# A change to a kernel

A Trainium2 kernel in raw Bass. Each change is traced through the code before it is run; then its result is given, and at the end why.

## The inputs

From the reference program:

~~~python
kernel_name = 'mk_macaron_d1_jaxref_r8_d07b52'
~~~

The reference program's inputs, by name, type and shape:

~~~text
L0_attn_x: float32 [4, 1024, 128]
L0_attn_w_qkv: float32 [128, 384]
L0_attn_w_proj: float32 [128, 128]
L0_ffn_router_w: float32 [128, 14]
L0_ffn_rms_w: float32 [14, 128]
L0_ffn_w1: float32 [14, 128, 256]
L0_ffn_w2: float32 [14, 256, 128]
L0_ffn_rms_w_s: float32 [2, 128]
L0_ffn_w1_s: float32 [2, 128, 256]
L0_ffn_w2_s: float32 [2, 256, 128]
~~~

## The kernel

This version passes the check below. Parts that the changes do not touch are left out, as marked.

~~~python
import math
from contextlib import ExitStack
import concourse.bass as bass
import numpy as np
from concourse import mybir
from concourse.alu_op_type import AluOpType as ALU
F32 = mybir.dt.float32
BF16 = mybir.dt.bfloat16
U32 = mybir.dt.uint32
I32 = mybir.dt.int32
ACT = mybir.ActivationFunctionType
AXX = mybir.AxisListType.X
P = 128
BATCH, SEQ, D = 4, 1024, 128
HEADS, DH = 16, 8
HID = 256
E_ROUTED, E_SHARED = 14, 2
EXPERTS = E_ROUTED + E_SHARED
LN_EPS, RMS_EPS, GATE_EPS = 1e-5, 1.1920929e-07, 1e-9
TILES = BATCH * SEQ // P
BT = SEQ // P
CT = 4
CHUNK = CT * P
# ... lines 24 to 30 stand in the diff
GC = CHUNKS // GROUPS
TOP_K = 2
RTILES = (TOP_K * GT * P + E_ROUTED * (P - 1)) // P
PAIRS = (RTILES + 1) // 2
RTILES = 2 * PAIRS
RS = 16
UNROLL = 4
LOOPS = (5, 2)
ROUTED = GROUPS * PAIRS
BLOCK = 4
BLOCKS = GT // BLOCK
# ... lines 42 to 46 left out
PARTS = 3
TERMS = PARTS * PARTS * DH
PASS1_ROWS = TERMS + PARTS
PASS2_ROWS = PASS1_ROWS + PARTS
# ... lines 51 to 84 left out
def uses_at(g, s):
    at = []
    if s == 1:
        at.append("o1")
    if s == 7:
        at.append("o0")
    if s == 8:
        at.append("max")
    if g == 0 and 2 <= s <= 5:
        at.append(("att0", "att1", "proj0", "proj1")[s - 2])
    if g == 1 and s in (3, 4, 5, 6, 9, 10, 11):
        at.append({3: "xn0", 4: "xn1", 5: "q0", 6: "q1", 9: "k0", 10: "k1", 11: "v0"}[s])
    if g == 2 and s == 0:
        at.append("v1")
    return at
NEXT_BATCHS = ("xn0", "xn1", "q0", "q1", "k0", "k1", "v0", "v1")
START = [(0, 0, 0, n) for n in (*NEXT_BATCHS, "max")]
USES = [(db, g, s, n) for db, g, s in BODY_STEPS for n in uses_at(g, s)]
USES_LAST = [(db, g, s, n) for db, g, s in LAST_STEPS for n in uses_at(g, s)
             if n not in NEXT_BATCHS and (g, s, n) != (UNITS - 1, 8, "max")]
# ... lines 105 to 116 stand in the diff
NORMED_AT = 16
PROLOGUE_PAIRS = [17, 18, 19, 20, 21, 22]
# ... lines 119 to 125 stand in the diff
EARLY_HEAD = {(2, 9): "T0", (2, 10): "T1L0", (2, 11): "T2L1", (3, 0): "T3L2", (3, 1): "L3"}
EARLY_CHOOSE = {2: (0, 1), 3: (2, 3, 4)}
# ... lines 128 to 134 stand in the diff
POOLS_BATCH = 2
POOLS_CHUNKS = range(POOLS_BATCH * BT // CT, (POOLS_BATCH + 1) * BT // CT)
STATS_AT = [7, 8, 9, 10]
NORM_TILES = BT // len(STATS_AT)
NORMED_IN = [3, 3, 2]
def build(nc, x, x_rows, w_qkv, w_proj, router_w, rms_w, w1, w2, rms_w_s, w1_s, w2_s, alibi, out):
    ctx = ExitStack()
    with ctx:
        def sb(name, shape, dt=F32):
            return ctx.enter_context(nc.sbuf_tensor(name, shape, dt))
        def sem(name):
# ... lines 146 to 169 left out
        xT2 = [sb(f"xT{i}", [P, CHUNK]) for i in range(2)]
        work = sb("work", [P, 2 * RING, CHUNK])
# ... lines 172 to 195 left out
        region_a = sb("region_a", [P, 4, SEQ])
        region_b = sb("region_b", [P, 4, SEQ])
        region_c = sb("region_c", [P, 4, SEQ])
        taken = [0]
        def table(*dims, rows=P):
            at = taken[0]
            taken[0] += int(np.prod(dims))
            assert taken[0] <= 4 * SEQ
            flat = region_a[0:rows, :, :].rearrange("p a n -> p (a n)")[:, at:taken[0]]
# ... lines 205 to 222 left out
        rest = region_b[:, 2, :]
        vst = region_b[:, 3, :].rearrange("p (t d) -> p t d", d=D)
        xh = region_b.rearrange("p a (t d) -> p (a t) d", d=D)
        def xh_tile(t):
            return xh[:, (t + GT) % TILES, :]
        got = [region.rearrange("p a (k t d) -> p (a k t) d", d=D, k=2).rearrange(
            "p (k t) d -> p k t d", k=TOP_K) for region in (region_a, region_c)]
        def got_rows(f, r, k, t):
            if f == 0 and r == 0:
                return xh[:, GT * (1 - t // BT) + BT * k + t % BT, :]
            return got[r][:, k, t, :]
        more_xT = region_a.rearrange("p a n -> p (a n)")[:, taken[0]:taken[0] + 2 * CHUNK]
        assert taken[0] + 2 * CHUNK <= 4 * SEQ
        w12c = [region_c[:, i, :].rearrange("p (a f) -> p a f", a=2) for i in range(UNROLL)]
        qp = sb("qp", [P, PARTS, SEQ], BF16)
        kp_f = sb("kp", [P, PARTS * SEQ // 2])
        kp = kp_f[:, :].bitcast(BF16).rearrange("p (c n) -> p c n", n=SEQ)
        vaug = sb("vaug", [P, BT, HEADS, VW])
        oT = [sb(f"oT{i}", [P, HALF]) for i in range(2)]
        xT = [kp_f[:, 0:CHUNK], kp_f[:, CHUNK:2 * CHUNK], more_xT[:, 0:CHUNK], more_xT[:, CHUNK:2 * CHUNK],
              xT2[0][:, :], xT2[1][:, :], oT[0][:, :], oT[1][:, :]]
        late_rows = region_c[:, :, :].rearrange("p a n -> p (a n)").bitcast(BF16).rearrange(
            "p (a h n) -> p a h n", a=2, h=GH)[0:PASS2_ROWS]
        qs = [sb(f"qs{g}", [PASS2_ROWS, GH, SEQ], BF16) for g in range(UNITS - 1)] + [late_rows[:, 0]]
        ks = [sb(f"ks{g}", [PASS2_ROWS, GH, SEQ], BF16) for g in range(UNITS - 1)] + [late_rows[:, 1]]
        ONES_ROWS = 16 * 2 * (UNITS - 1)
        pT = [[work[:, 4 * i + 2 * j:4 * i + 2 * j + 2, :] for j in range(2)] for i in range(2)]
        nmax = [sb(f"nmax{i}", [P, GH, BT]) for i in range(2)]
        nmax1 = sb("nmax_late_keys", [P, GH, 4])
        mrest = sb("mrest", [GH * BT, P])
        mp = sb("mp", [GH * BT, PARTS, P], BF16)
        rden = sb("rden", [P, 4, GH])
        al = region_c[:, 0, :]
        al_rest = vaug[:, :, :, :].rearrange("p t h c -> p (t h c)")[:, 0:SEQ]
        ap = qp
        sorted_x = [nc.dram_tensor(f"sorted_x{i}", [RTILES * P, D], F32, kind="Internal").ap()
                    for i in range(GROUPS)]
        sorted_y = [nc.dram_tensor(f"sorted_y{i}", [RTILES * P, D], F32, kind="Internal").ap()
                    for i in range(GROUPS)]
        q_scr = nc.dram_tensor("q_scr", [5, DH, HEADS, SEQ], BF16, kind="Internal").ap()
        k_scr = nc.dram_tensor("k_scr", [PARTS, DH, HEADS, SEQ], BF16, kind="Internal").ap()
        a_scr = nc.dram_tensor("a_scr", [PARTS, HEADS, SEQ], BF16, kind="Internal").ap()
        m_scr = nc.dram_tensor("m_scr", [2, PARTS, GH, BT, P], BF16, kind="Internal").ap()
        banks = ctx.enter_context(nc.psum_tensor("banks", [P, 8, 512], F32))
        ps_h = [banks[:, i, :] for i in range(RING)]
        ps_y = [banks[:, 4 + i, :] for i in range(2)]
        ps_l = banks[:, 5, :]
# ... lines 270 to 275 stand in the diff
        ps_1 = [banks[:, 4 + i, :] for i in range(2)]
        ps_o = banks[:, 6, :]
        ps_m = banks[:, 7, :]
        s_x = [sem(f"x_loaded{i}") for i in range(BATCH)]
        s_fill = [sem(f"sorted_filled{i}") for i in range(GROUPS)]
        s_wsh = sem("shared_weights_loaded")
        s_wrt = sem("routed_weights_loaded")
        s_wat = sem("attention_weights_loaded")
        s_al = sem("bias_loaded")
        s_id = sem("identity_made")
        s_c = sem("constants_made")
# ... lines 287 to 290 left out
        ffn = []
        for f in range(2):
# ... lines 293 to 298 left out
            o.xts = sem(f"f{f}_transposed_in_sbuf")
# ... lines 300 to 306 left out
            o.acc = sem(f"f{f}_shared_added")
# ... lines 308 to 317 left out
            ffn.append(o)
# ... lines 319 to 349 left out
        def _(sp):
            def load_batch(b):
                sp.dma_start(xs[:, b * BT:(b + 1) * BT, :], x[:, b * BT:(b + 1) * BT, :]).then_inc(s_x[b], 16)
            sp.dma_start(al[0:HEADS, :], alibi).then_inc(s_al, 16)
            for b in range(GT // BT):
                load_batch(b)
            for dst, src in ((wr[:, :], router_w),
# ... lines 357 to 360 left out
                sp.dma_start(dst, src).then_inc(s_wsh, 16)
            for b in range(GT // BT, BATCH):
                load_batch(b)
            def fill(i):
                for at in range(0, RTILES, TILES):
                    n = min(TILES, RTILES - at)
                    sp.dma_start(sorted_x[i][at * P:(at + n) * P, :], x_rows[0:n * P, :]).then_inc(s_fill[i], 16)
            fill(0)
            for dst, src in ((w1s[:, 0:E_ROUTED, :], w1.rearrange("e d f -> d e f")),
                             *[(w2s[:, 0:E_ROUTED, c, :], w2[:, c * P:(c + 1) * P, :].rearrange(
                                 "e p d -> p e d")) for c in range(2)]):
                sp.dma_start(dst, src).then_inc(s_wrt, 16)
            fill(1)
            for dst, src in ((wqkv[:, :], w_qkv), (wproj[:, :], w_proj)):
                sp.dma_start(dst, src).then_inc(s_wat, 16)
            def constant_rows():
                sp.wait_ge(s_c, 1)
                for g in range(UNITS - 1):
                    for rows in (qs[g][TERMS:PASS1_ROWS], ks[g][PASS1_ROWS:PASS2_ROWS]):
                        sp.dma_start(rows.rearrange("p h (c n) -> p (h c) n", n=P),
                                     onesb[0:PARTS, :].unsqueeze(1).to_broadcast([PARTS, GH * BT, P])
                                     ).then_inc(s_ones, 16)
            def write_bias():
                sp.wait_ge(s_alp, 1)
                sp.dma_start(a_scr.rearrange("c h n -> h c n"), ap[0:HEADS, :, :]).then_inc(s_alw, 16)
                sp.wait_ge(s_alw, 16)
                for g in range(UNITS - 1):
                    bias_rows(g)
            def bias_rows(g):
                sp.dma_start(ks[g][TERMS:PASS1_ROWS, :, :],
                             a_scr[:, g * GH:(g + 1) * GH, :]).then_inc(s_alr, 16)
            def write_queries(b):
                sp.wait_ge(s_parts, 2 * b + 1)
                for c in range(5):
                    sp.dma_start(q_scr[c].rearrange("d h n -> h d n"), qp[:, c % PARTS, :]).then_inc(s_pw, 16)
            def write_keys(b):
                sp.wait_ge(s_parts, 2 * b + 2)
                for c in range(PARTS):
                    sp.dma_start(k_scr[c].rearrange("d h n -> h d n"), kp[:, c, :]).then_inc(s_pw, 16)
                sp.wait_ge(s_pw, 128 * b + 128)
# ... lines 401 to 403 left out
            def load_block(g, a, dst, src):
                rows = slice(a * PARTS * DH, (a + 1) * PARTS * DH)
                sp.dma_start(dst[rows, :, :], src[:, :, g * GH:(g + 1) * GH, :].rearrange(
                    "c d h n -> (c d) h n")).then_inc(s_rows[g], 16)
            def load_rows(g, queries=True, keys=True):
                for a in range(PARTS):
                    if queries:
                        load_block(g, a, qs[g], q_scr[a:a + PARTS])
                    if keys:
                        load_block(g, a, ks[g], k_scr)
            def max_rows(b, g):
                u = b * UNITS + g
                sp.wait_ge(s_mp, u + 1)
                sp.dma_start(m_scr[g % 2].rearrange("c h t p -> (h t) c p"), mp[:, :, :]).then_inc(s_mw, 16)
                sp.wait_ge(s_mw, 16 * u + 16)
                sp.dma_start(qs[g][PASS1_ROWS:PASS2_ROWS, :, :],
                             m_scr[g % 2].rearrange("c h t p -> c h (t p)")).then_inc(s_mrow, 16)
            def rows_of(b, g, before):
                sp.wait_ge(s_pv, 2 + (before * UNITS + g + 1) * NS)
                load_rows(g)
            def pairs(f):
                o = ffn[f]
                def load(r, i, k):
                    q0 = r * PAIRS + k
                    if k >= 2 or r:
                        sp.wait_ge(o.pt, UNROLL * i + q0 - 1)
                    rows = sorted_x[r].rearrange("(j t p) d -> j p t d", p=P, t=2)
                    sp.dma_start(xld[q0 % 2][:, :, :], rows[bass.ds(UNROLL * i + k, 1)].rearrange(
                        "j p t d -> (j p) t d")).then_inc(o.xl[q0 % 2], 16)
                for r in range(GROUPS):
                    for s, count in moved(MOVES * SCATTERS[GROUPS * f + r], MOVES):
                        sp.wait_ge(s, count)
                    load(r, 0, 0)
                    load(r, 0, 1)
                    with sp.Fori(0, LOOPS[r]) as i:
# ... lines 439 to 446 left out
            sp.wait_ge(s_pw, 16 * 5)
# ... lines 448 to 453 left out
            sp.wait_ge(ffn[0].add, GROUPS * BLOCKS)
            sp.wait_ge(s_ones, ONES_ROWS)
            for rows in (qs[UNITS - 1][TERMS:PASS1_ROWS], ks[UNITS - 1][PASS1_ROWS:PASS2_ROWS]):
                sp.dma_start(rows, ks[0][PASS1_ROWS:PASS2_ROWS, :, :]).then_inc(s_alr, 16)
            bias_rows(UNITS - 1)
            load_rows(UNITS - 1)
            with sp.Fori(0, BATCH - 1) as b:
                max_rows(b, 1)
                max_rows(b, 2)
                write_parts(b + 1)
                rows_of(b + 1, 0, b)
                max_rows(b, 3)
                rows_of(b + 1, 1, b)
                max_rows(b + 1, 0)
                rows_of(b + 1, 2, b)
                rows_of(b + 1, 3, b)
            for g in range(1, UNITS):
                max_rows(BATCH - 1, g)
            pairs(1)
            for t in range(0, TILES, BLOCK):
                sp.wait_ge(ffn[1].add, t // BLOCK + 1)
                sp.dma_start(out[:, t:t + BLOCK, :], xs[:, t:t + BLOCK, :]).then_inc(s_out, 16)
            sp.wait_ge(s_out, 16 * (TILES // BLOCK))
        @block.gpsimd
        def _(pool):
            nc.gpsimd.memset(ident[:, :], 0.0)
            pool.drain()
            nc.gpsimd.affine_select(out=ident[:, :], in_=ident[:, :], compare_op=ALU.not_equal, fill=1.0,
                                    base=0, pattern=[[-1, P]], channel_multiplier=1)
            pool.drain().then_inc(s_id, 1)
            nc.gpsimd.memset(identb[:, :], 0.0)
            nc.gpsimd.memset(maskb[:, :], 0.0)
            nc.gpsimd.memset(minus_half[:, :], -0.5)
            nc.gpsimd.memset(ln_eps[:, :], LN_EPS)
            nc.gpsimd.memset(one[:, :], 1.0)
# ... lines 489 to 528 left out
            def ffn_norms(f, batches):
                o = ffn[f]
                for b in batches:
# ... lines 532 to 536 left out
                    for c in range(b * BT // CT, (b + 1) * BT // CT):
                        for t in range(c * CT, (c + 1) * CT):
# ... lines 539 to 541 left out
            def scatter(f, r, first=0, end=MOVES):
                o = ffn[f]
# ... lines 544 to 556 left out
            def gather(f, r, first=0, end=MOVES):
                o = ffn[f]
# ... lines 559 to 571 left out
            def split(src, parts, tmp, n):
                nc.gpsimd.tensor_tensor(parts[:n, 0, :], src[:n, :], one[:n, :].to_broadcast([n, SEQ]), ALU.mult)
# ... lines 574 to 591 left out
            def make_parts(b, base, names):
                at = {n: i for i, (_, _, _, n) in enumerate(names)}
                pool.wait_ge(s_free, base + at["q1"] + 2)
                pool.wait_ge(s_pw, 128 * b)
                split(qf, qp, rest, P)
                pool.drain().then_inc(s_parts, 1)
                pool.wait_ge(s_free, base + at["k1"] + 2)
# ... lines 599 to 612 left out
            with pool.Fori(0, BATCH - 1) as b:
                norm(b + 1)
                make_parts(b + 1, len(START) + b * len(USES), USES)
                pool.wait_ge(s_free, 2 + len(START) + b * len(USES) + [u[3] for u in USES].index("v1"))
                values(b + 1)
            ffn_norms(1, range(BATCH - 1))
            scatter(1, 0, 0, LAST_NORM_AT)
            ffn_norms(1, [BATCH - 1])
            scatter(1, 0, LAST_NORM_AT)
            scatter(1, 1)
            for r in range(GROUPS):
                gather(1, r)
        @block.scalar
        def _(act):
            def transposed(f, i):
                o = ffn[f]
                act.wait_ge(o.xt, i + 1)
                nc.scalar.activation(xT[i], ps_tr(f, i), ACT.Copy).then_inc(o.xts, 1)
            def exps(f, r):
                act.wait_ge(ffn[f].lgs, r + 1)
                nc.scalar.activation(ex[:, :, :], below[:, :, :], ACT.Exp).then_inc(ffn[f].ex, 1)
            def run_ffn(f, prologue=False):
                o = ffn[f]
                shared = SHARED_OF[f]
                late, late_units = shared + ROUTED, NH * CHUNKS - shared
# ... lines 638 to 648 stand in the diff
                    if n == EXPS_AT[f]:
                        exps(f, 1)
                def bring(r, i, k):
                    q0 = r * PAIRS + k
                    act.wait_ge(o.pt, UNROLL * i + q0 + 1)
                    act.wait_ge(o.h, shared + UNROLL * i + q0 - 1)
                    nc.scalar.activation(xTp[q0 % 2][:, :], ps_tp[q0 % 2][:, 0:2 * P],
                                         ACT.Copy).then_inc(o.pe, 1)
                def pair_tanh(r, i, k):
                    q0 = r * PAIRS + k
                    act.wait_ge(o.h, shared + UNROLL * i + q0 + 1)
                    nc.scalar.activation(th[q0 % 2], ps_h[q0 % 2], ACT.Tanh, scale=0.5).then_inc(o.t, 1)
                def out_rows(r, i, k):
                    q0 = r * PAIRS + k
                    act.wait_ge(o.used, RING + shared + UNROLL * i + q0 + 1)
                    act.wait_ge(o.ys[q0 % 2], 16 * (UNROLL // 2 * i + q0 // 2 + 1))
                    nc.scalar.activation(ysb[q0 % 2].rearrange("p t d -> p (t d)"),
                                         ps_y[q0 % 2][:, 0:2 * D], ACT.Copy).then_inc(o.ye, 1)
# ... lines 667 to 672 left out
                for r in range(GROUPS):
# ... lines 674 to 683 left out
                    for k in range(UNROLL * LOOPS[r], PAIRS):
# ... lines 685 to 690 left out
                        if prologue and r == GROUPS - 1 and k in PROLOGUE_PAIRS:
                            use(None, 0, PROLOGUE_PAIRS.index(k), START[PROLOGUE_PAIRS.index(k)][3])
                for m in range(late_units):
                    tanh(late + m)
# ... lines 695 to 697 left out
            def use(b, base, i, name):
# ... lines 699 to 707 left out
                if name[:-1] == "xn":
                    ins = nc.scalar.activation(xnT[:, cols], ps_m, ACT.Copy)
                elif name[:-1] == "q":
                    ins = nc.scalar.activation(qf[:, cols], ps_m, ACT.Copy, scale=DH ** -0.5)
                elif name[:-1] == "k":
                    ins = nc.scalar.activation(kf[:, cols], ps_m, ACT.Copy)
                elif name[:-1] == "v":
                    ins = nc.scalar.activation(vst[:, 4 * j:4 * j + 4, :].rearrange("p t d -> p (t d)"),
                                               ps_m, ACT.Copy)
                else:
                    ins = nc.scalar.activation(attT[:, cols], ps_m, ACT.Copy)
                ins.then_inc(s_free, 1)
            def output(u, ih):
                act.wait_ge(s_pv, 2 + u * NS + LAST_OF_HALF[ih] + 1)
                nc.scalar.activation(oT[ih][:, :], ps_o, ACT.Copy).then_inc(s_ot, 1)
# ... lines 723 to 752 left out
            for c in range(GC):
# ... lines 754 to 764 left out
        def _(dve):
            for f in range(2):
                dve.drain().then_inc(ffn[f].u, RING)
                dve.drain().then_inc(ffn[f].used, RING)
                dve.drain().then_inc(ffn[f].ye, 2)
                for i in range(2):
                    dve.drain().then_inc(ffn[f].ys[i], 16)
# ... lines 772 to 785 left out
            def batch_stats(f, b):
                statistics(b * BT, BT, b * BT)
                dve.drain().then_inc(ffn[f].mv, 1)
            def chunk_normed(f, c):
                b = c * CT // BT
                dve.wait_ge(ffn[f].rr, b + 1 if f or b < POOLS_BATCH else b)
                for t in range(c * CT, (c + 1) * CT):
                    nc.vector.tensor_scalar(xh_tile(t), xs[:, t, :], mv[:, t, 0:1], rr[:, t:t + 1],
                                            ALU.subtract, ALU.mult)
                dve.drain().then_inc(ffn[f].xh, 1)
            def add_part(f, r, i):
# ... lines 797 to 804 left out
                if k == TOP_K - 1:
                    dve.drain().then_inc(ffn[f].add, 1)
            def dispatch(f):
                o = ffn[f]
                def by_tile(a):
                    return a.rearrange("p e t -> p t e")
                def choose(r, part):
                    inv = inv_rms[:, r * GT:(r + 1) * GT]
                    if part == 0:
                        dve.wait_ge(o.lg, (r + 1) * GC)
                        nc.vector.tensor_tensor(
                            lg[:, :, :],
                            ps_l.rearrange("p (r t e) -> p r t e", r=GROUPS, t=GT)[:, r, :, 0:E_ROUTED],
# ... lines 818 to 821 left out
                    if part == 1:
# ... lines 823 to 830 left out
                    if part == 2:
                        for t in range(GT // 2):
                            nc.vector.max_index(ix8[:, t, :], mx8[:, t, :], lg[:, t, :])
                    if part == 3:
                        for t in range(GT // 2, GT):
                            nc.vector.max_index(ix8[:, t, :], mx8[:, t, :], lg[:, t, :])
                    if part == 4:
# ... lines 838 to 850 left out
                def place(r, part):
                    ranked = ps_1[0] if (f, r) == (1, 0) else ps_r
                    of_tile = ranked[:, 256:256 + E_ROUTED * GT]
                    before = ranked[:, 0:E_ROUTED * GT]
                    if part == 0:
# ... lines 856 to 863 left out
                    if part == 1:
# ... lines 865 to 875 left out
                    if part == 2:
# ... lines 877 to 887 left out
                    if part == 3:
# ... lines 889 to 895 left out
                    if part == 4:
# ... lines 897 to 908 left out
                return choose, place
            def run_ffn(f, choose, place, prologue=False):
                o = ffn[f]
                shared = SHARED_OF[f]
                late, late_units = shared + ROUTED, NH * CHUNKS - shared
# ... lines 914 to 917 left out
                def add_shared(c, n):
                    dve.drain()
                    dve.wait_ge(o.used, RING + n)
                    rows = xs[:, c * CT:(c + 1) * CT, :]
                    summed = ps_o if f == 0 and n > late else ps_y[0]
                    nc.vector.scalar_tensor_tensor(rows, summed.rearrange("p (t d) -> p t d", t=CT), 0.25,
                                                   rows, ALU.mult, ALU.add).then_inc(o.acc, 1)
                def shared_activations(n):
                    dve.wait_ge(o.used, n + 1)
                    activations(n, n % RING)
                if f == 0:
                    for part in range(5):
                        choose(0, part)
                    for part in range(5):
                        place(0, part)
# ... lines 933 to 959 stand in the diff
                                          min_val=0, max_val=EXPERTS * E_ROUTED - 1)
                    es = both % EXPERTS, both // EXPERTS
                    dve.wait_ge(o.used, RING + shared + UNROLL * i + q0 - UNROLL + 1)
                    for a in range(2):
                        last = nc.vector.tensor_copy(w12c[q0 % UNROLL][:, a:a + 1, :],
                                                     w12[:, bass.ds(es[a], 1), :])
                    last.then_inc(o.w1, 1)
                def pair_activations(r, i, k):
                    q0 = r * PAIRS + k
                    dve.wait_ge(o.used, RING + shared + UNROLL * i + q0 - 1)
                    activations(shared + UNROLL * i + q0, q0 % 2)
                for r in range(GROUPS):
# ... lines 972 to 977 left out
                    for k in range(UNROLL * LOOPS[r], PAIRS):
# ... lines 979 to 985 left out
                        if prologue and r == GROUPS - 1 and k in STATS_PAIRS:
                            at = STATS_PAIRS.index(k) * BT // len(STATS_PAIRS)
                            statistics(at, BT // len(STATS_PAIRS), at)
# ... lines 989 to 992 left out
                        if prologue and r == GROUPS - 1:
                            for kind, part in PARTS_AT_PAIR.get(k, ()):
                                first_parts(kind, part)
                def late_unit(m):
                    shared_activations(late + m)
                    if m >= NH and m % NH == (1 if f or m < HOLE_UNITS else 0):
                        add_shared((shared + m) // NH - 1, late + m // NH * NH)
                def finish():
                    add_shared(CHUNKS - 1, late + late_units)
# ... lines 1002 to 1004 left out
                for m in range(late_units if f else HOLE_UNITS):
                    late_unit(m)
                    if prologue:
                        for kind, part in PARTS_AT_LATE.get(m, ()):
                            first_parts(kind, part)
                    if f and m in LATE_ADD_FIRST:
                        add_part(f, 0, len(ADD_AT[f]) + LATE_ADD_FIRST.index(m))
                    for i in range(len(LATE_ADD_AT)):
                        if f and m == LATE_ADD_AT[i]:
# ... lines 1014 to 1017 left out
                if f:
                    for i in range(len(LATE_ADD_AT), TOP_K * BLOCKS):
# ... lines 1020 to 1073 left out
            def first_parts(kind, part):
                src, parts = (qf, qp) if kind == "q" else (kf, kp)
                if part == 0:
                    if kind == "q":
                        dve.wait_ge(s_alw, 16)
                    dve.wait_ge(s_free, [u[3] for u in START].index(kind + "1") + 2)
                    nc.vector.tensor_copy(parts[:, 0, :], src[:, :])
                if part == 1:
                    nc.vector.tensor_tensor(rest[:, :], src[:, :], parts[:, 0, :], ALU.subtract)
                if part == 2:
                    nc.vector.tensor_copy(parts[:, 1, :], rest[:, :])
                if part == 3:
# ... lines 1086 to 1089 left out
            def steps(b0, span, uses, last=False):
                base = len(START) + b0 * len(USES)
                before = []
                for db, g, s in span:
# ... lines 1094 to 1104 left out
                    if g == 0 and s in STATS_AT and not last:
                        at = STATS_AT.index(s) * NORM_TILES
                        statistics((b + 1) * BT + at, NORM_TILES, at)
# ... lines 1108 to 1117 left out
                    if last and g == 2 and s < GC:
# ... lines 1119 to 1121 left out
                        chunk_normed(1, s)
                    if last and g == 3 and s == 0:
                        batch_stats(1, 2)
                    if last and g == UNITS - 1:
                        for part in EARLY_CHOOSE.get(s, ()):
                            choose(0, part)
                        for part in EARLY_PLACE.get(s, ()):
                            place(0, part)
# ... lines 1130 to 1151 left out
            for b in range(GT // BT, BATCH):
                for c in range(GC // 2):
                    chunk_normed(0, (b - GT // BT) * GC // 2 + c)
# ... lines 1155 to 1158 left out
            choose, place = dispatch(1)
            for n in range(NB):
                reduce_bank(0, 0, n)
                if n + UNITS_AHEAD in UNIT_BANKS:
                    late_unit(HOLE_UNITS + UNIT_BANKS.index(n + UNITS_AHEAD))
                if n == UNIT_BANKS[-1] + 1:
                    finish()
                    dve.drain()
                    nc.vector.memset(ps_o, 0.0).then_inc(s_oz, 1)
            join_maxima(0)
            use(0, 0, len(START) - 1, 0, "max", None)
            for n in range(EARLY):
                reduce_bank(1, 1, n)
            add_rest()
            steps(0, FIRST_STEPS, [])
            with dve.Fori(0, BATCH - 1) as b:
                steps(b, BODY_STEPS, USES)
# ... lines 1176 to 1181 stand in the diff
        @block.tensor
        def _(pe):
            mm = nc.tensor.matmul
            pe.wait_ge(s_id, 1)
            pe.wait_ge(s_wsh, 16 * 6)
            nc.tensor.transpose(ps_t[0][:, 0:EXPERTS], rms_rows[:, :], ident[0:EXPERTS, 0:EXPERTS]
                                ).then_inc(s_rmsT, 1)
            pe.wait_ge(s_wready, 1)
            def transposes(f, c):
                o = ffn[f]
                if f == 0 and c in POOLS_CHUNKS:
                    pe.wait_ge(o.xh2, c - POOLS_CHUNKS.start + 1)
                else:
                    pe.wait_ge(o.xh, c + 1 if f or c < POOLS_CHUNKS.start else c + 1 - len(POOLS_CHUNKS))
                if c >= (1 if f else 2):
                    pe.wait_ge(o.xts, c if f and c < GC else c - 1)
                for t in range(CT):
                    last = nc.tensor.transpose(ps_tr(f, c)[:, t * P:(t + 1) * P],
                                               xh_tile(c * CT + t), ident[:, :])
                last.then_inc(o.xt, 1)
            def logits(f, c):
                pe.wait_ge(ffn[f].xts, c + 1)
                if c == GC:
                    pe.wait_ge(ffn[f].lgs, 1)
                for t in range(CT):
                    at = (c * CT + t) * RS
                    last = mm(ps_l[:, at:at + E_ROUTED], xT[c][:, t * P:(t + 1) * P],
                              wr[:, :], start=True, stop=True)
                last.then_inc(ffn[f].lg, 1)
            def ranks(f, r):
                o = ffn[f]
                pe.wait_ge(o.cho, r + 1)
                if r:
                    pe.wait_ge(o.pos, r)
                into = ps_1[0] if (f, r) == (1, 0) else ps_r
                c = chosen[:, :, :].rearrange("p e t -> p (e t)")
                w = E_ROUTED * GT
                mm(into[:, 0:w], tri[:, :], c, start=True, stop=True)
                mm(into[:, 256:256 + w], onesb[:, :], c, start=True, stop=True).then_inc(o.cnt, 1)
            def head(f):
                transposes(f, 0)
                for c in range(GC):
                    if c + 1 < GC:
                        transposes(f, c + 1)
                    logits(f, c)
            def run_ffn(f, prologue=False):
                o = ffn[f]
                shared = SHARED_OF[f]
                late, late_units = shared + ROUTED, NH * CHUNKS - shared
                def hidden(n, x_from):
                    pe.wait_ge(o.u, n + 1)
                    e, half = HALVES[(n if n < shared else n - late) % NH]
                    mm(ps_h[n % RING], w1s[:, e, half * P:(half + 1) * P], x_from,
                       start=True, stop=True).then_inc(o.h, 1)
                def product(n):
                    m = n if n < shared else n - late + shared
                    c, (e, half) = m // NH, HALVES[m % NH]
                    if m % NH == 0 and c:
                        pe.wait_ge(o.acc, c)
                    if f and n == late:
                        pe.wait_ge(o.ye, 2 + ROUTED - 1)
                    pe.wait_ge(o.u, RING + n + 1)
                    into = ps_o if f == 0 and n >= late else ps_y[0]
                    for t in range(CT):
                        last = mm(into[:, t * D:(t + 1) * D],
                                  uu[n % RING][:, t * P:(t + 1) * P], w2s[:, e, half, :],
                                  start=(m % NH == 0 and t == 0), stop=(m % NH == NH - 1),
                                  skip_group_check=True)
                    last.then_inc(o.used, 1)
                pe.wait_ge(s_c, 1)
                if f == 0:
# ... lines 1253 to 1279 stand in the diff
                    q0 = r * PAIRS + k
                    pe.wait_ge(o.xl[q0 % 2], 16 * (UNROLL // 2 * i + q0 // 2 + 1))
                    if k >= 2 or r:
                        pe.wait_ge(o.pe, UNROLL * i + q0 - 1)
                    for t in range(2):
                        last = nc.tensor.transpose(ps_tp[q0 % 2][:, t * P:(t + 1) * P], xld[q0 % 2][:, t, :],
                                                   ident[:, :])
                    last.then_inc(o.pt, 1)
                def pair_hidden(r, i, k):
                    q0 = r * PAIRS + k
                    pe.wait_ge(o.pe, UNROLL * i + q0 + 1)
                    pe.wait_ge(o.w1, UNROLL * i + q0 + 1)
                    pe.wait_ge(o.u, RING + shared + UNROLL * i + q0 - 1)
                    for half in range(2):
                        for a in range(2):
                            at = (2 * half + a) * P
                            last = mm(ps_h[q0 % 2][:, at:at + P],
# ... lines 1297 to 1299 left out
                def pair_products(r, i, k):
                    q0 = r * PAIRS + k
                    pe.wait_ge(o.ye, UNROLL * i + q0 + 1)
                    pe.wait_ge(o.u, RING + shared + UNROLL * i + q0 + 1)
                    for a in range(2):
                        for half in range(2):
                            at = (2 * half + a) * P
                            last = mm(ps_y[q0 % 2][:, a * D:(a + 1) * D], uu[q0 % 2][:, at:at + P],
# ... lines 1308 to 1313 left out
                pe.wait_ge(o.u, RING + shared)
                pe.wait_ge(o.acc, shared // NH)
                for r in range(GROUPS):
# ... lines 1317 to 1324 left out
                    for k in range(UNROLL * LOOPS[r], PAIRS):
# ... lines 1326 to 1329 left out
                        elif r == GROUPS - 1:
                            hidden(late, xT[shared // NH])
                            hidden(late + 1, xT[shared // NH])
                        pair_products(r, 0, k)
                        if prologue and r == GROUPS - 1 and k in PROLOGUE_PAIRS:
                            use(0, 0, PROLOGUE_PAIRS.index(k), START[PROLOGUE_PAIRS.index(k)][3], 0, 0)
                def late_unit(m):
                    if m + 2 < late_units:
                        hidden(late + m + 2, xT[(shared + m + 2) // NH])
                    product(late + m)
# ... lines 1340 to 1345 left out
            def first_pass(u, b, g, n):
                pieces, half = BANKS[n]
                if n == 0:
                    pe.wait_ge(s_rows[g], 16 * 2 * PARTS * (b + 1))
# ... lines 1350 to 1352 left out
                for j, (h, it, j0, w) in enumerate(pieces):
                    dst = ps_1[n % 2][:, j * w:(j + 1) * w]
                    diagonal = j0 + w == (it + 1) * P
                    last = mm(dst, qs[g][0:PASS1_ROWS, h, it * P:(it + 1) * P],
                              ks[g][0:PASS1_ROWS, h, j0:j0 + w], start=True, stop=not diagonal)
                    if diagonal:
                        last = mm(dst[:, w - P:w], identb[:, :], maskb[:, :], start=False, stop=True)
                last.then_inc(s_b1, 1)
            def scores(u, g, s, pair):
                jt, i0, w, ih = STEPS[s]
                pe.wait_ge(s_e, u * 2 * NS + 2 * s + pair + 1)
                for j in range(2):
                    h = 2 * pair + j
                    diagonal = i0 == jt * P
                    last = mm(ps_s[pair][:, j, 0:w], ks[g][:, h, jt * P:(jt + 1) * P],
                              qs[g][:, h, i0:i0 + w], start=True, stop=not diagonal)
                    if diagonal:
                        last = mm(ps_s[pair][:, j, 0:P], maskb[:, :], identb[:, :], start=False, stop=True)
                last.then_inc(s_s, 1)
            def weigh(u, b, g, s):
# ... lines 1373 to 1378 left out
                for h in range(GH):
                    last = mm(ps_o[32 * h:32 * h + VW, i0 - HALF * ih:HALF],
# ... lines 1381 to 1383 left out
            def use(b, base, i, name, u, g):
# ... lines 1385 to 1398 left out
                elif kind in ("q", "k"):
                    at = 0 if kind == "q" else D
                    last = mm(ps_m, wqkv[:, at:at + D], xnT[:, cols], start=True, stop=True)
                elif kind in ("v", "proj"):
                    src, w = (xnT, wqkv[:, 2 * D:]) if kind == "v" else (attT, wproj[:, :])
                    for t in range(4):
                        last = mm(ps_m[:, t * D:(t + 1) * D], src[:, (4 * j + t) * P:(4 * j + t + 1) * P], w,
# ... lines 1406 to 1409 left out
                else:
                    for t in range(4):
                        last = nc.tensor.transpose(ps_m[:, t * P:(t + 1) * P], oT[j][:, t * P:(t + 1) * P],
                                                   ident[:, :])
                last.then_inc(s_use, 1)
            def steps(b0, span, uses, last=False):
                base = len(START) + b0 * len(USES)
                for db, g, s in span:
# ... lines 1418 to 1448 left out
                    if last:
# ... lines 1450 to 1454 left out
                        if "L" in early:
                            logits(1, int(early[-1]))
                        if (g, s) == (UNITS - 1, EARLY_RANKS):
                            ranks(1, 0)
# ... lines 1459 to 1462 left out
            pe.wait_ge(ffn[0].ye, 2 + ROUTED)
            for n in range(NB):
                first_pass(0, 0, 0, n)
                if n in UNIT_BANKS:
                    late_unit(HOLE_UNITS + UNIT_BANKS.index(n))
# ... lines 1468 to 1472 left out
            pe.wait_ge(ffn[0].u, RING + NH * CHUNKS + ROUTED)
# ... lines 1474 to 1484 left out
def kernel(L0_attn_x, L0_attn_w_qkv, L0_attn_w_proj, L0_ffn_router_w, L0_ffn_rms_w, L0_ffn_w1,
# ... lines 1486 to 1491 left out
    alibi = slopes[:, None] * np.arange(SEQ, dtype=np.float32)[None, :]
# ... lines 1493 to 1501 left out
    out = nc.dram_tensor("out", (BATCH, SEQ, D), F32, kind="ExternalOutput").ap()
# ... lines 1503 to 1507 left out
~~~

## The check

Each version is built for the chip and then run in the instruction-level simulator with its race detector on. The run must end, and the outputs must be finite and agree with the reference within bounds. A version can fail by a data race, a semaphore race, a deadlock, NaN or inf, wrong values, a read of memory that it has not written, or a refusal by the build. The simulator fills memory that was never written with NaN and refuses most reads of bytes that still belong to an earlier tile.

## Change 1, to the kernel above

~~~diff
--- before.py
+++ after.py
@@ -24,7 +24,7 @@
 CHUNKS = TILES // CT
 HALVES = [(e, half) for e in range(E_ROUTED, EXPERTS) for half in range(2)]
 NH = len(HALVES)
-SHARED_OF = (NH * CHUNKS // 2, NH * CHUNKS // 2)
+SHARED_OF = (NH * CHUNKS // 2, 2 * NH)
 RING = 4
 GROUPS = 2
 GT = TILES // GROUPS
@@ -105,12 +105,12 @@
 END = [(1, 0, 1, "o1"), (1, 0, 2, "att0"), (1, 0, 3, "att1"), (1, 0, 4, "proj0"), (1, 0, 5, "proj1")]
 def numbered(uses, g, s, db=0):
     return [(i, n) for i, (d, ug, us, n) in enumerate(uses) if (d, ug, us) == (db, g, s)]
-SHARED_FIRST = NH
-CHOOSE_AT = ([0, 1, 2, 3, 4], [5, 6, 7, 8, 9])
-PLACE_AT = ([6, 7, 8, 9, 10], [11, 12, 13, 14, 15])
-EXPS_AT = (3, 7)
+SHARED_FIRST = 2
+CHOOSE_AT = ([0, 1, 2, 3, 4], [2, 3, 4, 5, 6])
+PLACE_AT = [6, 7, 8, 9, 10]
+EXPS_AT = (3, 5)
 SCALE_FROM = 9
-RANKS_AT = (4, 9)
+RANKS_AT = (4, 5)
 ADD_AT = ([7, 8, 12, 13], [9, 10, 15, 16, 21, 22])
 GATHER_FIRST = 18
 STATS_PAIRS = [10, 14]
@@ -119,7 +119,7 @@
 STEPS_ADD_AT = [0, 0, 1, 1, 2, 3, 4, 5]
 PROLOGUE_LATE = len(NEXT_BATCHS) - len(PROLOGUE_PAIRS)
 LATE_ADD_FIRST = [3, 4]
-LATE_ADD_AT = [8, 9, 15]
+LATE_ADD_AT = [11, 12, 18, 19]
 HOLE_UNITS = 8
 UNIT_BANKS = [4, 8, 12, 16, 20, 24, 28, 32]
 UNITS_AHEAD = 2
@@ -128,7 +128,7 @@
 EARLY_EXPS = 5
 EARLY_RANKS = 4
 EARLY_PLACE = {5: (0, 1), 6: (2, 3, 4)}
-LAST_NORM_AT = 10
+LAST_NORM_AT = 12
 assert HOLE_UNITS + len(UNIT_BANKS) == NH * CHUNKS - SHARED_OF[0]
 PARTS_AT_PAIR = {21: [("q", 0)], 22: [("q", 1)]}
 PARTS_AT_LATE = {0: [("q", 2), ("q", 3)], 1: [("k", 0), ("k", 1)], 2: [("k", 2)], 3: [("k", 3)]}
@@ -270,6 +270,8 @@
         ps_t = [banks[:, 6, :], banks[:, 4, :]]
         ps_r = banks[:, 7, :]
         def ps_tr(f, c):
+            if f and c == CHUNKS - 1:
+                return ps_r
             return ps_t[1] if f and c < GC else ps_t[c % 2]
         ps_tp = [banks[:, 2 + i, :] for i in range(2)]
         ps_s = [banks[:, 2 * i:2 * i + 2, :] for i in range(2)]
@@ -638,11 +640,12 @@
                 def tanh(n):
                     act.wait_ge(o.h, n + 1)
                     nc.scalar.activation(th[n % RING], ps_h[n % RING], ACT.Tanh, scale=0.5).then_inc(o.t, 1)
-                for n in range(SHARED_FIRST if f else 0):
-                    tanh(n)
                 if f == 0:
                     exps(f, 0)
                 for c in range(GC, CHUNKS):
+                    if f and c == GC + 2:
+                        for n in range(SHARED_FIRST):
+                            tanh(n)
                     transposed(f, c)
                 for n in range(SHARED_FIRST if f else 0, shared):
                     tanh(n)
@@ -933,27 +936,30 @@
                     for c in range(POOLS_CHUNKS.stop, CHUNKS):
                         chunk_normed(f, c)
                     bias_parts()
-                for n in range(SHARED_FIRST if f else 0):
-                    if f and n:
-                        chunk_normed(f, POOLS_CHUNKS.start + n - 1)
-                    shared_activations(n)
                 if f:
-                    add_shared(0, SHARED_FIRST)
-                    for c in range(POOLS_CHUNKS.stop + 1, CHUNKS):
+                    chunk_normed(f, GC + 1)
+                    for n in range(SHARED_FIRST):
+                        shared_activations(n)
+                    for c in range(GC + 2, CHUNKS):
                         chunk_normed(f, c)
                 for n in range(SHARED_FIRST if f else 0, shared):
                     if n in CHOOSE_AT[f]:
                         choose(1, CHOOSE_AT[f].index(n))
-                    if n in PLACE_AT[f]:
-                        place(1, PLACE_AT[f].index(n))
+                    if f == 0 and n in PLACE_AT:
+                        place(1, PLACE_AT.index(n))
                     if f == 0 and n == SCALE_FROM:
                         dve.wait_ge(s_wrt, 48)
                     shared_activations(n)
                     if f == 0 and n >= SCALE_FROM:
                         scale_weights(range(2 * (n - SCALE_FROM), min(2 * (n - SCALE_FROM + 1), E_ROUTED)))
-                    if n % NH == 1 and n // NH > (1 if f else 0):
+                    if n % NH == 1 and n // NH > 0:
                         add_shared(n // NH - 1, (n // NH) * NH)
+                if f:
+                    for part in range(4):
+                        place(1, part)
                 add_shared(shared // NH - 1, shared)
+                if f:
+                    place(1, 4)
                 def pair_weights(r, i, k):
                     q0 = r * PAIRS + k
                     both = dve.value_load(pair_e[r][0:1, bass.ds(UNROLL * i + k, 1)],
@@ -1176,6 +1182,8 @@
             steps(BATCH - 1, LAST_STEPS, USES_LAST, True)
             for i, (_, _, _, name) in enumerate(END):
                 use(BATCH - 1, len(START) + (BATCH - 1) * len(USES) + len(USES_LAST), i, 0, name, None)
+                if name == "proj0":
+                    chunk_normed(1, GC)
             dve.drain()
             batch_stats(1, BATCH - 1)
             run_ffn(1, choose, place)
@@ -1253,27 +1261,34 @@
                     pe.wait_ge(s_wready, 1)
                 if f:
                     pe.wait_ge(o.pos, 1)
-                for n in range(2):
-                    hidden(n, xT[n // NH])
-                for n in range(SHARED_FIRST if f else 0):
-                    if n + 2 < SHARED_FIRST:
-                        hidden(n + 2, xT[(n + 2) // NH])
-                    product(n)
-                for c in range(GC, CHUNKS):
-                    if f and c == GC + 1:
-                        pe.wait_ge(o.acc, 1)
-                    transposes(f, c)
-                    if f == 0 and c == GC + 1:
-                        ranks(f, 0)
-                    if c > GC:
-                        logits(f, c - 1)
-                logits(f, CHUNKS - 1)
-                for n in range(SHARED_FIRST, SHARED_FIRST + 2) if f else ():
-                    hidden(n, xT[n // NH])
-                for n in range(SHARED_FIRST if f else 0, shared):
+                def shared_unit(n):
                     if n + 2 < shared:
                         hidden(n + 2, xT[(n + 2) // NH])
                     product(n)
+                if f:
+                    transposes(f, GC)
+                for n in range(2):
+                    hidden(n, xT[n // NH])
+                if f:
+                    transposes(f, GC + 1)
+                    logits(f, GC)
+                    logits(f, GC + 1)
+                    for n in range(SHARED_FIRST):
+                        shared_unit(n)
+                    transposes(f, GC + 2)
+                    transposes(f, GC + 3)
+                    logits(f, GC + 2)
+                    logits(f, GC + 3)
+                else:
+                    for c in range(GC, CHUNKS):
+                        transposes(f, c)
+                        if c == GC + 1:
+                            ranks(f, 0)
+                        if c > GC:
+                            logits(f, c - 1)
+                    logits(f, CHUNKS - 1)
+                for n in range(SHARED_FIRST if f else 0, shared):
+                    shared_unit(n)
                     if n == RANKS_AT[f]:
                         ranks(f, 1)
                 def pair_transposes(r, i, k):
~~~

### Trace

1. Hunks in diff order:
 - `SHARED_OF[1]` goes from 16 to 8.
 - `SHARED_FIRST` becomes 2. The choose, place, exps and ranks indices move, and `PLACE_AT` becomes a flat list.
 - `LATE_ADD_AT` gets four entries, and `LAST_NORM_AT` goes from 10 to 12.
 - `ps_tr(1, 7)` moves from bank 4 to bank 7 (`ps_r`).
 - ACT: `tanh` 0 and 1 sit between `transposed` 5 and 6.
 - DVE: `chunk_normed(1, 5)`, two activations, chunks 6 and 7, then units 2..7. Place parts 0..3 come before the last `add_shared`, part 4 after it.
 - DVE END: `chunk_normed(1, GC)` follows `proj0`.
 - PE: new order of transposes, logits and shared units for f=1.

2. Constants. CHUNKS=8, NH=4, GC=4, GT=16. RTILES is first (4096+1778)//128=45, so PAIRS=23 and ROUTED=46. For f=1, `late` is 8+46=54 and `late_units` is 32-8=24. 54%4 is 2, and the old 62%4 is 2, so the ring phase is unchanged.

3. PE/ACT/DVE start of f=1: is there a cycle?
 - PE: `transposes(1,4)` needs `xh`>=5, given by the END call. `transposes(1,5)` needs `xh`>=6, given by `chunk_normed(f, GC + 1)`, which waits `rr`>=3.
 - ACT then evacuates chunks 4 and 5 and runs `tanh` 0 and 1 on `h`>=1 and 2, both issued.
 - DVE activations 0 and 1 meet `used`>=1 and 2 from the RING preset. Products 0 and 1 wait `u`>=5 and 6.
 - Chunks 6 and 7 follow on DVE, then PE transposes and logits, whose ACT part precedes `tanh(2)`.
 No cycle appears. The interior of `scatter` before `ffn_norms(1, [3])` is left out.

4. Banks. Chunk 5's transpose is in bank 4, which is also `ps_y[0]`. `logits(f, GC + 1)` waits `xts`>=6 before product 0 starts there, so ACT has read it. Chunk 7 in bank 7 cannot disturb the open sum in bank 4. The last `ps_m` user in bank 7 is `proj1`. `chunk_normed(1,7)` is behind it on DVE, and `xh`>=8 carries that order to PE. `ranks(1,1)` into bank 7 follows `logits(7)`, which waited `xts`>=8. The PSUM collision rule is met by these waits.

5. Choose, ranks, adds. `choose(1,0)` at n=2 waits `lg`>=8; PE issues those logits before unit 2. `ranks(f,1)` after unit 5 waits `cho`>=2, set by choose part 4 at DVE n=6, which precedes activation 6. `add_shared(0, 4)` at n=5 waits `used`>=8, meaning products 0..3. Product 4 waits `acc`>=1. After the loop `add_shared(1, 8)` gives `acc`=2, which matches `pe.wait_ge(o.acc, shared // NH)`. These counts agree.

6. END: `xh_tile(16..19)` is `xh[0..3]`, the first 512 columns of `region_b[:, 0, :]`. Which name lives there is in omitted lines (205 to 222). If it is `attT`, proj0 read exactly those columns and proj1 reads the other half; the printed lines do not decide it.

7. Late units now start at chunk 2. PE issues `hidden(late, xT[shared // NH])` with `xT[2]`, where the old code used `xT[4]`. In `late_unit`, `xT[(shared + m + 2) // NH]` gives xT[2] for m=0,1, xT[3] for m=2..5 (m=5: 15//4=3), and xT[7] at m=21. Do `xT[2]` and `xT[3]` survive the routed phase? They are `more_xT[:, 0:CHUNK]` and `more_xT[:, CHUNK:2 * CHUNK]`, a slice of `region_a` at `taken[0]`. The old late chunks 4..7 were in `xT2` and `oT`, outside `region_a`.

8. Who else writes `region_a`? `got` gives region_a to r=0, and `got_rows(1, 0, k, t)` returns `got[0][:, k, t, :]`. That is 2*16 tiles of 128 columns: 4096 columns, all of `region_a`. `more_xT` therefore lies inside the gather's destination, whatever `taken[0]` is. In the old version chunks 2 and 3 were consumed by shared units 8..15, before the first pair and so before group 0's results existed to be gathered.

9. Might the hidden waits of `gather` (559 to 571) hold it until the late units end? The consumer settles it. `ADD_AT[1]` has six entries, 9 to 22, fitting pair indices; the loop that uses them is left out. `LATE_ADD_FIRST = [3, 4]` then calls `add_part(f, 0, 6)` and `add_part(f, 0, 7)`, the last two of TOP_K*BLOCKS=8 parts. So all of got[0] must be gathered by DVE late m=4. A gather that waited for PE's later hidden units could not serve that.

10. First against last reads. `hidden(late)` to `hidden(late+3)` read xT[2], `hidden(late+4)` to `hidden(late+7)` read xT[3]. `hidden(late + 7)` is issued in PE `late_unit(5)`, after `product(late + 4)`, which waits `acc`>=3. That `acc` comes from DVE `add_shared(2, late + 4)` at m=5, after `add_part(1, 0, 7)` at m=4. So on every schedule gathered rows have replaced xT[3] before that matmul: it multiplies the wrong operand.

11. Are earlier reads ordered with the gather? `hidden(late)` and `hidden(late+1)` are issued at the last routed pair and wait only `u` of the ring. Parts 6 and 7 are first consumed at m=3 and 4, so no printed wait puts their gather writes before or after the matmuls of m<3. Part 7 is k=1, t=12..15, inside the k=1, t=8..15 columns 3072 to 4095. `taken[0]` is at most 3072 by the assert but its value is unseen; above 2048, `more_xT` overlaps that range. A DMA write and a PE read of the same SBUF bytes are then unordered. The Trainium skill's DMA page says that a DMA's data has landed only at the full count of its completion semaphore, and PE waits on none of the gather's here.

12. Remaining places. Late product indices agree modulo NH. Late adds run from m=5 (chunk 2) to `finish` (chunk 7), and `acc` values match. `LATE_ADD_AT` with four entries stays below m=24. Nothing else fails on printed lines.

13. Weighing. Moving chunks 2 and 3 behind the routed experts leaves their transposed inputs in region_a while gather(1,0) fills it. Corruption of xT[3] is certain; an unordered gather write against a late matmul read comes earlier and is what the race detector should report. A data race is forecast, with wrong values the alternative if the overlapped columns happen to be ordered through DVE.

Verdict before the run: it fails with a data race (chance of passing: 5 in 100).

### Result

The version failed with a data race.

~~~text
RaceCondition: Single-core race (core 0)
READ(region_a) without proper synchronization with prior op WRITE(region_a) that updates rows_moved1 to 1680, but this READ only waited on rows_moved1 >= 1664. The prior op is SDMA packets on SWDGE queue 0 (qPoolDynamic) engines 0,1,2,3,4,5,6,7,8,9,10,11,12,13,14,15 (#209 on engine 0).
Prior Instruction I-1672 :  PL DMACopy out=[dt.float32@region_a_set+3072:[[4096, 128], [1, 128]]] in=[dt.float32@sorted_y0_set:[[128, 5888], [1, 128]], dt.uint32@pos0_set+24:[[32, 128], [1, 1]], R[Pool_last_index_1670]] queue=qPoolDynamic mode=Copy oob_is_err=True cce_op=AluOpType.bypass single_packet=False ant_dge_precooked=False  update:S[rows_moved1]+=16
Current Instruction I-12704 :  PE Matmult wait:S[f1_act_ready]>=55 out=[dt.float32@banks_set+1024:[[4096, 128], [1, 512]]] in=[dt.float32@region_a_set+2916:[[4096, 128], [1, 512]], dt.float32@w12_set+7168:[[8192, 128], [1, 128]]] start_tensor_calc=True stop_tensor_calc=True tile_size=(128, 128) tile_position=(0, 0)  update:S[f1_hidden]++1
~~~

## Trying a fix

Step 11 found it: f1_act_ready>=55 marks hidden(late), reading xT[2] at column 2916 while the gather writes from 3072. FFN 1 needs chunks 2 and 3 in idle SBUF, such as qp. Chunk 2's store has the same slip: add>=3 likely precedes add_shared(2), so it needs acc.

~~~diff
--- before.py
+++ after.py
@@ -235,5 +235,6 @@
         assert taken[0] + 2 * CHUNK <= 4 * SEQ
         w12c = [region_c[:, i, :].rearrange("p (a f) -> p a f", a=2) for i in range(UNROLL)]
-        qp = sb("qp", [P, PARTS, SEQ], BF16)
+        qp_f = sb("qp", [P, PARTS * SEQ // 2])
+        qp = qp_f[:, :].bitcast(BF16).rearrange("p (c n) -> p c n", n=SEQ)
         kp_f = sb("kp", [P, PARTS * SEQ // 2])
         kp = kp_f[:, :].bitcast(BF16).rearrange("p (c n) -> p c n", n=SEQ)
@@ -242,4 +243,5 @@
         xT = [kp_f[:, 0:CHUNK], kp_f[:, CHUNK:2 * CHUNK], more_xT[:, 0:CHUNK], more_xT[:, CHUNK:2 * CHUNK],
               xT2[0][:, :], xT2[1][:, :], oT[0][:, :], oT[1][:, :]]
+        x_of = [xT, xT[0:2] + [qp_f[:, 0:CHUNK], qp_f[:, CHUNK:2 * CHUNK]] + xT[4:]]
         late_rows = region_c[:, :, :].rearrange("p a n -> p (a n)").bitcast(BF16).rearrange(
             "p (a h n) -> p a h n", a=2, h=GH)[0:PASS2_ROWS]
@@ -475,4 +477,5 @@
             for t in range(0, TILES, BLOCK):
                 sp.wait_ge(ffn[1].add, t // BLOCK + 1)
+                sp.wait_ge(ffn[1].acc, t // BLOCK + 1)
                 sp.dma_start(out[:, t:t + BLOCK, :], xs[:, t:t + BLOCK, :]).then_inc(s_out, 16)
             sp.wait_ge(s_out, 16 * (TILES // BLOCK))
@@ -630,5 +633,5 @@
                 o = ffn[f]
                 act.wait_ge(o.xt, i + 1)
-                nc.scalar.activation(xT[i], ps_tr(f, i), ACT.Copy).then_inc(o.xts, 1)
+                nc.scalar.activation(x_of[f][i], ps_tr(f, i), ACT.Copy).then_inc(o.xts, 1)
             def exps(f, r):
                 act.wait_ge(ffn[f].lgs, r + 1)
@@ -1214,5 +1217,5 @@
                 for t in range(CT):
                     at = (c * CT + t) * RS
-                    last = mm(ps_l[:, at:at + E_ROUTED], xT[c][:, t * P:(t + 1) * P],
+                    last = mm(ps_l[:, at:at + E_ROUTED], x_of[f][c][:, t * P:(t + 1) * P],
                               wr[:, :], start=True, stop=True)
                 last.then_inc(ffn[f].lg, 1)
@@ -1237,4 +1240,5 @@
                 shared = SHARED_OF[f]
                 late, late_units = shared + ROUTED, NH * CHUNKS - shared
+                xT = x_of[f]
                 def hidden(n, x_from):
                     pe.wait_ge(o.u, n + 1)
~~~

FFN 1 no longer reads more_xT, so the gather may fill region_a. The last queries leave qp before s_pw lets SP load the rows that PE awaits, which orders ACT's new writes as it does for kp. The qp size stays 1536 words per partition, and FFN 0 keeps its old inputs. Each store also waits for its shared sum; acc reaches 8. Left-out uses of qp or xT, and hidden late faults, are the main risks. Chance of passing: 77 in 100.

The patched version passed the check.

The run confirms that the reported race is gone with the whole patch in place, in the simulator; it was not run on a chip. The patch cures the reported fault: FFN 1 keeps chunks 2 and 3 out of the gather's destination, and late units stay late. It gives up no printed part of the change. No run tested the `acc` wait alone; the try's "likely" rests on the left-out lines of `add_part`.

## Why change 1 failed

The rule comes from `got_rows(1, 0, k, t)`: the gather fills all of `region_a`, so no operand that must outlive the gather may stay there. Before the change, units 8 to 15 consumed `xT[2]` and `xT[3]` ahead of the first pair, which protected the same lines.

A second rule, which no run tested alone, concerns `xs`: a block's store needs every add into it, shared and gathered. `add` is raised only by `add_part`, so it covers the shared add only if that add comes earlier on DVE. That held while chunks 2 and 3 were summed before the routed phase.

The Trainium skill's DMA page says that data has landed only at the full semaphore count. Here a wait for that count would order the two accesses but not mend the kernel, since the matmul needs the bytes from before the gather. A chip would be harmed too, because the late matmul can read gathered rows (not run).

The trace in hindsight. The forecast was right. Step 11 decided it, with `taken[0]` unseen; the message gives 2916, inside its "above 2048" condition.

Step 12 is false where it says "Nothing else fails on printed lines." By step 9 all eight group 0 parts are done by m=4, so `add` reaches 4 and SP may store block 3, while `add_shared(3, ...)` still writes those `xs` rows at m=9. The failing version has no wait on `acc` there; the patched version adds one. That race was not run.

Step 9 guessed that the `ADD_AT` entries fit pair indices, and step 10 leans on the left-out head of `add_part`. The doubts of steps 3 and 6, about the scatter and `attT`, are closed in the simulator by the patched version, which keeps those lines.

To carry over. When work is moved past a later phase, check for each operand it still reads whether that phase's writes reuse the bytes, and for each result it writes whether the output store waits on the moved write.
